# A change to a kernel

A Trainium2 kernel in raw Bass. Each change is traced through the code before it is run; then its result is given, and at the end why.

## The inputs

From the reference program:

~~~python
kernel_name = 'mk_seq_postln_d1_jaxref_r4_7253f3'
~~~

The reference program's inputs, by name, type and shape:

~~~text
L0_attn_x: float32 [8, 1024, 256]
L0_attn_Wq: float32 [256, 256]
L0_attn_bq: float32 [256]
L0_attn_Wk: float32 [256, 256]
L0_attn_bk: float32 [256]
L0_attn_Wv: float32 [256, 256]
L0_attn_bv: float32 [256]
L0_attn_Wo: float32 [256, 256]
L0_attn_bo: float32 [256]
L0_attn_ln_g: float32 [256]
L0_attn_ln_b: float32 [256]
L0_ffn_ln1_g: float32 [256]
L0_ffn_ln1_b: float32 [256]
L0_ffn_w1: float32 [1024, 256]
L0_ffn_b1: float32 [1024]
L0_ffn_ln2_g: float32 [1024]
L0_ffn_ln2_b: float32 [1024]
L0_ffn_w2: float32 [256, 1024]
L0_ffn_b2: float32 [256]
~~~

## The kernel

This version passes the check below. Parts that the changes do not touch are left out, as marked.

~~~python
from contextlib import ExitStack
import numpy as np
import concourse.bass as bass
from concourse import mybir
F32 = mybir.dt.float32
F32R = mybir.dt.float32r
ALU = mybir.AluOpType
ACT = mybir.ActivationFunctionType
AX_X = mybir.AxisListType.X
P = 128
EPS = 1e-5
ROUNDER = 1.5 * 2.0 ** 23
VEC = {}
# ... lines 14 to 16 left out
    VEC[_name] = (_at, _n)
    _at += _n
NVEC = _at
# ... lines 20 to 23 left out
def both_halves(nc, x_tok, x_chan, wq, wk, wv, wo, w1, w2, vecs_d, rows_d, ident_d, mask_d, x1_scratch, out):
    NB, _, T, C = x_tok.shape
# ... lines 26 to 30 left out
    GROUP = 4
    NG = T // GROUP
    HALF = N // 2
    F = w1.shape[2]
    FC = F // P
    RW = C + P
    TB = 4
    TOK = TB * P
    NK = NB * T // TB
# ... lines 40 to 44 left out
    DEPTH = 4
# ... lines 46 to 49 left out
    with ExitStack() as ctx:
        def sb(name, shape, dt=F32):
            return ctx.enter_context(nc.sbuf_tensor(name, shape, dt))
        def sem(name):
            return ctx.enter_context(nc.semaphore(name))
        ring = ctx.enter_context(nc.psum_tensor("ring", [P, 4, 512], F32))
        ff_yps = ctx.enter_context(nc.psum_tensor("qps_sps_aps_then_y", [P, TB, 512], F32))
        qps, sps, aps = ff_yps[:, 0], ff_yps[:, 1], ff_yps[:, 2:4]
# ... lines 58 to 63 left out
        bias1 = sb("bias1", [P, FC])
# ... lines 65 to 71 left out
        vparts = sb("vparts", [P, NVEC, 2], F32R)
# ... lines 73 to 109 left out
        nhalf = sb("nhalf", [P, T])
        fence = sb("fence", [P, 1])
        tern_bias = sb("tern_bias", [P, 3])
        ff_xn = sb("ff_xn", [P, TB, C])
        ff_g_hi = sb("ff_g_hi", [P, FC], F32R)
        ff_flat, ff_g_safe, ff_g_all, ff_g_inv, ff_rho, ff_sig = (sb(n, [P, FC]) for n in
# ... lines 116 to 118 left out
        ff_bnZ, ff_mvZ, ff_veZ, ff_rsZ = sb("ff_bnZ", [P, TB, 6]), sb("ff_mvZ", [P, TB, 2]), sb("ff_veZ", [P, TB]), sb("ff_rsZ", [P, TB])
        ff_nmr = sb("ff_nmr", [P, TB])
        ff_sums = sb("ff_sums", [P, TB])
        ff_nmu = sb("ff_nmu", [P, TB])
        ff_msq = sb("ff_msq", [P, TB])
# ... lines 124 to 129 stand in the diff
        w_raw = dying("w_raw", [P, 4, CH, C])
        xc = dying("xc", [P, CH, N])
        more = dying("more", [P, XB * TB * (C + 1) - 2 * CH * N])
        xc_hi, xc_lo, qw = [None] * 2, [None] * 2, [None] * 2
        xc_hi[0] = dying("xc_hi0", [P, CH, N], F32R)
        xc_lo[0] = dying("xc_lo0", [P, CH, N], F32R)
        more = dying("more_w2", [P, 2 * FC])
        for par in range(2):
            qw[par] = dying(f"qw{par}", [P, T, C])
# ... lines 139 to 145 left out
        t2 = sb("t2_over_xc_hi0", [P, FC, C], F32R)
        ff_w2 = sb("ff_w2_over_xc_lo0", [P, FC, C + 2], F32R)
# ... lines 148 to 151 left out
        ff_sq = sb("ff_sq_over_ek_et_hi", [P, FC, TOK])
        ff_z = sb("ff_z_over_et_lo", [P, 2, TB, C])
# ... lines 154 to 171 left out
        f_round, f_top, f_tern, f_bias, f_rows, f_bsum, f_out = (
            sem(s) for s in ("f_round", "f_top", "f_tern", "f_bias", "f_rows", "f_bsum", "f_out"))
# ... lines 174 to 199 left out
        ff_y_mm = sem("ff_y_mm")
        ff_sum_p, ff_sum_d = sem("ff_sum_p"), sem("ff_sum_d")
        ff_r_tr, ff_r_sum, ff_r_mean, ff_r_sq, ff_r_var, ff_r_eps, ff_r_rstd, ff_r_gain = (
# ... lines 203 to 208 stand in the diff
        def vec(name, c):
            return vecs[:, VEC[name][0] + c:VEC[name][0] + c + 1]
        def s_cols(c):
            return (0, P) if c == 0 else (C, RW)
        def q_bank(v):
            return aps[:, 1] if v % 2 == 0 else qps
        def m_cols(c):
            return (P, RW) if c == 0 else (0, C)
        f_tern_out = [t1[:].rearrange("p a f -> p (a f)"), t2[:].rearrange("p m c -> p (m c)")]
# ... lines 218 to 231 left out
        def _(sp):
            sp.dma_start(w_raw[:, 0], wq).then_inc(w_in[0], 16)
            sp.dma_start(rows[:, 0], rows_d[:, 0]).then_inc(bq_in, 16)
            for h in range(2):
                sp.dma_start(xc[:, :, h * HALF:(h + 1) * HALF], x_chan[0][:, :, h * HALF:(h + 1) * HALF]
                             ).then_inc(first_in[h], 16)
            sp.dma_start(w_raw[:, 1], wk).then_inc(w_in[1], 16)
            sp.dma_start(vecs[:], vecs_d).then_inc(v_in, 16)
            for n, w in ((2, wv), (3, wo)):
                sp.dma_start(w_raw[:, n], w).then_inc(w_in[n], 16)
            def chan_load(b):
                if not 0 <= b < NB:
                    return
                sp.wait_ge(xc_lo_ok, CH * b)
                sp.dma_start(xc[:], x_chan[b]).then_inc(xc_in, 16)
            def tok_load(b):
                if not 0 <= b < NB:
                    return
                wait_for(sp, z_ok, T * (b - 1))
                sp.dma_start(xt[:, b % 2], x_tok[b]).then_inc(xt_in[b % 2], 16)
            def store(b):
                if not 0 <= b < NB:
                    return
                for g in range(NG):
                    sp.wait_ge(x1_ok, T * b + GROUP * (g + 1))
                    sp.dma_start(x1_scratch[b, :, g * GROUP:(g + 1) * GROUP], z[:, g * GROUP:(g + 1) * GROUP]
                                 ).then_inc(x1_out, 16)
            def ff_load(k):
                sp.dma_start(ff_x1[:, k % XB], x1_scratch[k // 2, :, (k % 2) * TB:(k % 2 + 1) * TB]
                             ).then_inc(ff_x1_in[k % XB], 16)
            def ff_load_over(k):
                sp.wait_ge(ff_n_ok, TB * (k - XB + 1))
                sp.wait_ge(ff_x1c_ok, PIECES * (k - XB + 1))
                ff_load(k)
            def ff_store(k):
                dst = out[k // 2, :, (k % 2) * TB:(k % 2 + 1) * TB]
                sp.wait_ge(ff_o_ok, TB * (k + 1))
                sp.dma_start(dst, ff_z[:, k % 2]).then_inc(ff_o_out[k % 2], 16)
            chan_load(1)
            sp.dma_start(xt[:, 0], x_tok[0]).then_inc(xt_in[0], 16)
            sp.dma_start(ident[:], ident_d).then_inc(m_in, 16)
            sp.dma_start(mask[:], mask_d).then_inc(m_in, 16)
            sp.dma_start(rows[:, 1:], rows_d[:, 1:]).then_inc(rows_in, 16)
            for b in range(NB):
# ... lines 276 to 278 left out
                if b == 0:
                    sp.wait_ge(rows_mm, 1)
                    sp.dma_start(f_raw, w1.rearrange("p a f -> p (a f)")).then_inc(f_in, 16)
                if b == 3:
                    sp.wait_ge(f_tern, 4)
                    sp.dma_start(f_raw, w2.rearrange("p a f -> p (a f)")).then_inc(f_in, 16)
            sp.wait_ge(x1_out, 16 * NG * (NB - 2))
            sp.wait_ge(f_tern, 8)
            sp.wait_ge(xc_lo_ok, CH * NB)
# ... lines 288 to 292 left out
            sp.wait_ge(x1_out, 16 * NG * NB)
            for k in range(1, NK):
                if k >= 2:
                    ff_store(k - 2)
# ... lines 297 to 305 stand in the diff
            for n, value in enumerate((ROUNDER + 1.0, 2.0, -1.0)):
                nc.gpsimd.memset(tern_bias[:, n:n + 1], value).then_inc(half_ok, 1)
            def chan_lo(b, c):
                if not 1 <= b < NB:
# ... lines 310 to 315 left out
            def tok_lo(b, g):
                if not 0 <= b < NB:
                    return
                ts = slice(g * GROUP, (g + 1) * GROUP)
                pool.wait_ge(xt_hi_ok, b + 1)
                wait_for(pool, xe_mm, b)
                nc.gpsimd.tensor_tensor(xt_lo[:, ts], xt[:, b % 2, ts], xt_hi[:, ts].bitcast(F32), ALU.subtract
                                        ).then_inc(xt_lo_ok, 1)
                pool.wait_ge(xt_lo_ok, NG * b + g + 1)
            def tok_c(b, g):
                if not 0 <= b < NB:
                    return
                ts = slice(g * GROUP, (g + 1) * GROUP)
# ... lines 329 to 331 left out
                nc.gpsimd.tensor_tensor(xt[:, b % 2, ts], xt[:, b % 2, ts],
                                        c_row[:].rearrange("p (o c) -> p o c", o=1).to_broadcast([P, GROUP, C]),
                                        ALU.add).then_inc(xt_c_ok, 1)
                pool.wait_ge(xt_c_ok, NG * b + g + 1)
            def q_normalise(b, g):
# ... lines 337 to 340 left out
                nc.gpsimd.tensor_tensor(
                    v, v, qinv[:, g].rearrange("p (h o) -> p h o", o=1).to_broadcast([P, GROUP * HEADS, D]),
                    ALU.mult).then_inc(q_norm, 1)
                pool.wait_ge(q_norm, NG * b + g + 1)
            def attention_rstd(b, g):
                if not 0 <= b < NB:
                    return
                gs = slice(g * GROUP, (g + 1) * GROUP)
                pool.wait_ge(a_var, T * b + GROUP * (g + 1))
                nc.gpsimd.tensor_tensor(veA[:, gs], mvA[:, gs, 1], eps[:, gs], ALU.add).then_inc(a_eps, 1)
                pool.wait_ge(a_eps, NG * b + g + 1)
                nc.gpsimd.tensor_tensor(rsA[:, gs], veA[:, gs], nhalf[:, gs], ALU.pow).then_inc(a_rstd, 1)
            def norm_rstd(b, g):
                if not 0 <= b < NB:
                    return
                gs = slice(g * GROUP, (g + 1) * GROUP)
                n = NG * b + g + 1
                pool.wait_ge(z_sq, T * b + GROUP * (g + 1))
                nc.gpsimd.tensor_tensor(vaZ[:, gs], zss[:, gs], inv_c[:, gs], ALU.mult).then_inc(z_var, 1)
                pool.wait_ge(z_var, n)
                nc.gpsimd.tensor_tensor(veZ[:, gs], vaZ[:, gs], eps[:, gs], ALU.add).then_inc(z_eps, 1)
                pool.wait_ge(z_eps, n)
                nc.gpsimd.tensor_tensor(rsZ[:, gs], veZ[:, gs], nhalf[:, gs], ALU.pow).then_inc(z_rstd, 1)
                pool.wait_ge(z_rstd, n)
                nc.gpsimd.tensor_tensor(nmr[:, gs], znm[:, gs], rsZ[:, gs], ALU.mult).then_inc(z_fin, 1)
                nc.gpsimd.tensor_tensor(vaZ[:, gs], vaZ[:, gs], rsZ[:, gs], ALU.mult).then_inc(z_fin, 1)
                pool.wait_ge(z_fin, 4 * n - 2)
                nc.gpsimd.tensor_tensor(vaZ[:, gs], vaZ[:, gs], rsZ[:, gs], ALU.mult).then_inc(z_fin, 1)
                pool.wait_ge(z_fin, 4 * n - 1)
                nc.gpsimd.tensor_tensor(z[:, gs, C], vaZ[:, gs], eps[:, gs], ALU.add).then_inc(z_fin, 1)
            def ternary_round(n):
                pool.wait_ge(f_scale, n + 1)
                for j in range(4):
                    nc.gpsimd.tensor_scalar(f_quarter(j), f_quarter(j), wscale[:, n:n + 1], ROUNDER, ALU.mult, ALU.add
                                            ).then_inc(f_round, 1)
                    pool.wait_ge(f_round, 4 * n + j + 1)
            def ff_norm_rstd(k):
                if not 0 <= k < NK:
# ... lines 379 to 381 left out
                nc.gpsimd.tensor_tensor(ff_rs1[:], ff_x1[:, k % XB, :, C], nhalf[:, 0:TB], ALU.pow).then_inc(ff_n_rstd, 1)
            def ff_hidden_rstd(k):
                if not 0 <= k < NK:
                    return
                pool.wait_ge(ff_r_eps, k + 1)
                nc.gpsimd.tensor_tensor(ff_rsH[:], ff_var[:], nhalf[:, 0:TB], ALU.pow).then_inc(ff_r_rstd, 1)
            def ff_out_rstd(k):
                if not 0 <= k < NK:
# ... lines 390 to 392 left out
                nc.gpsimd.tensor_tensor(ff_rsZ[:], ff_veZ[:], nhalf[:, 0:TB], ALU.pow).then_inc(ff_z_rstd, 1)
            def ff_keep_residual(k, piece):
                if not 0 <= k < NK:
                    return
                n = TB // PIECES
                ts = slice(piece * n, (piece + 1) * n)
                pool.wait_ge(ff_x1_in[k % XB], 16 * (k // XB + 1))
# ... lines 400 to 405 stand in the diff
            def ff_square_sum(k, m):
                if not 0 <= k < NK:
                    return
                pool.wait_ge(ff_sq_ok, FC * k + m + 1)
                if m > 1:
                    pool.wait_ge(ff_sum_p, P_ADDS * k + m - 1)
                else:
                    wait_for(pool, ff_sum_d, D_ADDS * k)
                a = ff_sq[:, 0] if m == 1 else ff_accp[:]
                nc.gpsimd.tensor_tensor(ff_accp[:], a, ff_sq[:, m], ALU.add).then_inc(ff_sum_p, 1)
            nc.gpsimd.memset(inv_c[:], 1.0 / C).then_inc(half_ok, 1)
            nc.gpsimd.memset(eps[:], EPS).then_inc(half_ok, 1)
# ... lines 418 to 454 left out
            ff_square_sum(0, 1)
            ff_square_sum(0, 2)
            ff_square_sum(0, 3)
            attention_rstd(NB - 1, 0)
            ff_square_sum(0, 4)
            ff_square_sum(0, 5)
# ... lines 461 to 463 left out
            ff_square_sum(1, 1)
            ff_square_sum(1, 2)
# ... lines 466 to 468 left out
            ff_square_sum(1, 3)
            ff_square_sum(1, 4)
            ff_square_sum(1, 5)
            ff_norm_rstd(4)
            norm_rstd(NB - 1, 1)
            ff_keep_residual(2, 0)
            ff_keep_residual(2, 1)
            ff_square_sum(2, 1)
# ... lines 477 to 483 stand in the diff
                ff_norm_rstd(k + 1)
                ff_keep_residual(k - 1, 0)
                ff_keep_residual(k - 1, 1)
                ff_square_sum(k - 1, 1)
# ... lines 488 to 493 stand in the diff
                if not 1 <= b < NB:
                    return
                act.wait_ge(xc_in, 16 * b)
# ... lines 497 to 502 left out
            def fold_wo():
                act.wait_ge(w_in[3], 16)
                act.wait_ge(v_in, 16)
                for c in range(CH):
                    nc.scalar.activation(lnb_wo[:, c], w_raw[:, 3, c], ACT.Copy, scale=vec("ln_b", c)
                                         ).then_inc(w_scaled, 1)
                act.wait_ge(w_scaled, CH)
                for c in range(CH):
                    nc.scalar.activation(w_raw[:, 3, c], w_raw[:, 3, c], ACT.Copy, scale=vec("ln_g", c)
# ... lines 512 to 525 left out
            def k_exponent(b, c):
# ... lines 527 to 531 left out
                nc.scalar.activation(ek[:, c], ring[:, 2 * c:2 * c + 2].rearrange("p a n -> p (a n)"),
                                     ACT.Exp, bias=kbias[:, c:c + 1], accum_out=esum[:, c:c + 1]
# ... lines 534 to 578 left out
            def normalise(b, g):
# ... lines 580 to 582 left out
                for t in range(g * GROUP, (g + 1) * GROUP):
                    nc.scalar.activation(z[:, t, 0:C], z[:, t, 0:C], ACT.Identity, bias=nmr[:, t:t + 1],
                                         scale=rsZ[:, t:t + 1]).then_inc(x1_ok, 1)
# ... lines 586 to 601 left out
            def ternary_out(n, j):
# ... lines 603 to 605 left out
                nc.scalar.activation(f_tern_out[n][:, j * 512:(j + 1) * 512], f_quarter(j), ACT.Identity,
                                     bias=tern_bias[:, 2:3]).then_inc(f_tern, 1)
            def ff_ht_high(k, c):
# ... lines 609 to 611 left out
                wait_for(act, ff_h_mm, FC * (k - 1))
                nc.scalar.activation(ff_ht_hi[:, k % 2, c], ff_ht_bank(k, c), ACT.Copy, scale=ff_gain1[:, c:c + 1]
                                     ).then_inc(ff_ht_hi_ok, 1)
            def ff_gelu(k, m):
                if not 0 <= k < NK:
                    return
                act.wait_ge(ff_h_mm, FC * k + m + 1)
                if k == 0 and m == 0:
                    act.wait_ge(f_out, 1)
# ... lines 621 to 638 left out
            def scale_w2():
                act.wait_ge(ff_g_step, 1)
                act.wait_ge(f_tern, 8)
                for m in range(FC):
                    nc.scalar.activation(ff_w2[:, m, 0:C], t2[:, m].bitcast(F32), ACT.Copy,
                                         scale=ff_g_hi[:, m:m + 1].bitcast(F32)).then_inc(ff_w2_ok, 1)
            def ff_normalise_out(k, ts):
# ... lines 646 to 648 left out
                for t in ts:
                    nc.scalar.activation(ff_z[:, k % 2, t], ff_z[:, k % 2, t], ACT.Identity, bias=ff_nmr[:, t:t + 1],
                                         scale=ff_rsZ[:, t:t + 1]).then_inc(ff_o_ok, 1)
# ... lines 652 to 805 left out
            ff_ht_high(3, 0)
            ff_gelu(2, 2)
            ff_square_and_high(2, 2)
            ff_ht_high(3, 1)
# ... lines 810 to 816 stand in the diff
                ff_gelu(k - 1, 6)
                ff_square_and_high(k - 1, 5)
                ff_square_and_high(k - 1, 6)
                ff_gelu(k - 1, 7)
# ... lines 821 to 826 left out
                ff_gelu(k, 2)
                ff_square_and_high(k, 2)
                ff_normalise_out(k - 3, (0, 1))
                ff_ht_high(k + 1, 1)
# ... lines 831 to 836 stand in the diff
            nc.vector.memset(part[:].bitcast(F32), 2.0 / P).then_inc(consts, 1)
            def split_lo(out, full, hi):
                return nc.vector.tensor_tensor(out, full, hi.bitcast(F32), ALU.subtract)
            def weight_low(n):
# ... lines 841 to 844 left out
            def split_vectors():
                dve.wait_ge(v_in, 16)
                nc.vector.tensor_copy(vparts[:, :, 0], vecs[:]).then_inc(v_hi_ok, 1)
                dve.wait_ge(v_hi_ok, 1)
                split_lo(vparts[:, :, 1], vecs[:], vparts[:, :, 0]).then_inc(v_ready, 1)
# ... lines 850 to 855 left out
            def q_centre(b, v):
# ... lines 857 to 859 left out
                nc.vector.tensor_tensor(
                    qw[b % 2][:, 2 * v:2 * v + 2].rearrange("p t (h d) -> p (t h) d", d=D),
                    q_bank(v).rearrange("p (h d) -> p h d", d=D),
                    qmx[:, v % 2].rearrange("p (h o) -> p h o", o=1).to_broadcast([P, 2 * HEADS, D]),
                    ALU.subtract).then_inc(q_sub, 1)
            def q_denominator(b, g):
# ... lines 866 to 868 left out
                nc.vector.tensor_reduce(qsum[:, g], qw[b % 2][:, g * GROUP:(g + 1) * GROUP].rearrange(
                    "p t (h d) -> p (t h) d", d=D), AX_X, ALU.add).then_inc(q_sum, 1)
# ... lines 871 to 875 left out
            def ternary_scales(n):
                dve.wait_ge(f_sum, n + 1)
                nc.vector.tensor_scalar(wmean[:, n:n + 1], aps[:, 0, 0:1], 1.0 / (C * F), 1e-5, ALU.mult, ALU.max
# ... lines 879 to 883 left out
                if n == 0:
                    g1 = VEC["ln1_g"][0]
                    dve.wait_ge(f_step, 1)
                    nc.vector.tensor_scalar(ff_gain1[:], vecs[:, g1:g1 + CH], wstep[:, 0:1], None, ALU.mult
                                            ).then_inc(ff_gain_ok, 1)
            def folded_bias():
                dve.wait_ge(f_bias, 1)
                nc.vector.tensor_reduce(bsum[:], qps[:, 0:2 * FC].rearrange("p (m o) -> p m o", o=2), AX_X, ALU.add
                                        ).then_inc(f_bsum, 1)
                dve.wait_ge(f_bsum, 1)
                nc.vector.scalar_tensor_tensor(
                    out=bias1[:], in0=bsum[:], scalar=wstep[:, 0:1],
                    in1=vecs[:, VEC["b1"][0]:VEC["b1"][0] + FC], op0=ALU.mult, op1=ALU.add).then_inc(f_out, 1)
            def folded_rows():
                dve.wait_ge(f_rows, 1)
                nc.vector.tensor_copy(ff_u_row[:], qps[:, 0:C]).then_inc(f_out, 1)
                nc.vector.scalar_tensor_tensor(
                    out=ff_c_row[:], in0=qps[:, C:2 * C], scalar=wstep[:, 1:2], in1=rows[:, ROW["b2"]],
                    op0=ALU.mult, op1=ALU.add).then_inc(f_out, 1)
# ... lines 903 to 914 left out
            def state(b):
# ... lines 916 to 919 left out
                for c in range(CH):
                    nc.vector.scalar_tensor_tensor(
                        out=s_f[:, c], in0=sps[:, c * C + c * P:c * C + (c + 1) * P], scalar=einv[:, c:c + 1],
                        in1=rows[:, ROW["bv"], c * P:(c + 1) * P], op0=ALU.mult, op1=ALU.add).then_inc(s_norm, 1)
                dve.wait_ge(s_norm, CH * (b + 1))
                for c in range(CH):
                    s0, s1 = s_cols(c)
                    nc.vector.tensor_tensor(r_f[:, c, s0:s1], s_f[:, c], mask[:], ALU.mult).then_inc(s_mask, 1)
                dve.wait_ge(s_mask, CH * (b + 1))
                for c in range(CH):
                    s0, s1 = s_cols(c)
                    nc.vector.tensor_reduce(srow[:, c:c + 1], r_f[:, c, s0:s1], AX_X, ALU.add).then_inc(s_sum, 1)
                dve.wait_ge(s_sum, CH * (b + 1))
                nc.vector.tensor_scalar(nmean[:], srow[:], -1.0 / C, None, ALU.mult).then_inc(s_mean, 1)
# ... lines 934 to 939 left out
            def projected(b):
# ... lines 941 to 944 left out
                for c in range(CH):
                    m0, m1 = m_cols(c)
                    nc.vector.scalar_tensor_tensor(
                        out=r_f[:, c, m0:m1], in0=u_row[:], scalar=nmean[:, c:c + 1],
                        in1=sps[:, c * C:(c + 1) * C], op0=ALU.mult, op1=ALU.add).then_inc(m_cent, 1)
# ... lines 950 to 954 left out
            def out_variance(b, g):
                if not 0 <= b < NB:
                    return
                ts = range(g * GROUP, (g + 1) * GROUP)
# ... lines 959 to 961 left out
                for t in ts:
                    nc.vector.bn_aggr(mvA[:, t], bnA[:, t]).then_inc(a_var, 1)
            def residual(b, g):
# ... lines 965 to 969 left out
                for t in range(g * GROUP, (g + 1) * GROUP):
                    nc.vector.scalar_tensor_tensor(
                        out=z[:, t, 0:C], in0=z[:, t, 0:C], scalar=rsA[:, t:t + 1],
                        in1=xt[:, b % 2, t], op0=ALU.mult, op1=ALU.add, accum_out=zsum[:, t:t + 1]).then_inc(z_ok, 1)
                gs = slice(g * GROUP, (g + 1) * GROUP)
                dve.wait_ge(z_ok, T * b + GROUP * (g + 1))
                nc.vector.tensor_scalar(znm[:, gs], zsum[:, gs], -1.0 / C, None, ALU.mult).then_inc(z_mean, 1)
# ... lines 977 to 1006 left out
            def ff_split_gain():
# ... lines 1008 to 1012 left out
                nc.vector.tensor_tensor(ff_g_safe[:], ff_g_hi[:].bitcast(F32), ff_flat[:], ALU.add).then_inc(ff_g_step, 1)
                nc.vector.tensor_tensor(ff_g_all[:], g, ff_flat[:], ALU.add).then_inc(ff_g_step, 1)
# ... lines 1015 to 1017 left out
                nc.vector.tensor_tensor(ff_rho[:], ff_g_all[:], ff_g_inv[:], ALU.mult).then_inc(ff_g_step, 1)
# ... lines 1019 to 1021 left out
                nc.vector.tensor_scalar(ff_sig[:], ff_flat[:], -1.0 / F, None, ALU.mult).then_inc(ff_g_step, 1)
# ... lines 1023 to 1036 left out
            def ff_ht_low(k, c):
# ... lines 1038 to 1040 left out
                nc.vector.scalar_tensor_tensor(
                    out=ff_ht_lo[:, k % 2, c], in0=ff_ht_bank(k, c), scalar=ff_gain1[:, c:c + 1],
                    in1=ff_ht_hi[:, k % 2, c].bitcast(F32), op0=ALU.mult, op1=ALU.subtract).then_inc(ff_ht_lo_ok, 1)
            def ff_act_low(k, m):
                if not 0 <= k < NK:
                    return
                dve.wait_ge(ff_hi_ok, FC * k + m + 1)
                nc.vector.scalar_tensor_tensor(
                    out=ff_a_lo[:, m % DEPTH], in0=ff_bank(k, m), scalar=ff_rho[:, m:m + 1],
                    in1=ff_a_hi[:, m % DEPTH].bitcast(F32), op0=ALU.mult, op1=ALU.subtract).then_inc(ff_lo_ok, 1)
            def ff_square_sum(k, m):
                if not 0 <= k < NK:
                    return
                dve.wait_ge(ff_sq_ok, FC * k + m + 1)
                wait_for(dve, ff_r_tr, k)
                if k == 0:
                    dve.wait_ge(xe_mm, NB)
                nc.vector.tensor_tensor(ff_accd[:], ff_sq[:, m - 1], ff_sq[:, m], ALU.add).then_inc(ff_sum_d, 1)
            def ff_square_total(k):
                if not 0 <= k < NK:
                    return
                dve.wait_ge(ff_sum_d, D_ADDS * (k + 1) - 1)
                dve.wait_ge(ff_sum_p, P_ADDS * (k + 1))
                nc.vector.tensor_tensor(ff_accd[:], ff_accd[:], ff_accp[:], ALU.add).then_inc(ff_sum_d, 1)
            def ff_hidden_mean(k):
                if not 0 <= k < NK:
                    return
                dve.wait_ge(ff_y_mm, FC * (k + 1))
                nc.vector.tensor_reduce(ff_nmu[:], ff_yps[:, :, C:C + 2], AX_X, ALU.add).then_inc(ff_r_mean, 1)
                dve.wait_ge(ff_r_mean, k + 1)
            def ff_centre_y(k, ts):
                if not 0 <= k < NK:
                    return
                for t in ts:
                    nc.vector.scalar_tensor_tensor(
                        out=ff_yc[:, t], in0=ff_u_row[:], scalar=ff_nmu[:, t:t + 1], in1=ff_yps[:, t, 0:C],
                        op0=ALU.mult, op1=ALU.add).then_inc(ff_yc_ok, 1)
            def ff_hidden_stats(k):
                if not 0 <= k < NK:
                    return
                dve.wait_ge(ff_r_tr, k + 1)
                nc.vector.tensor_reduce(ff_sums[:], ff_sum_bank(k).rearrange("p (t n) -> p t n", n=P), AX_X, ALU.add
                                        ).then_inc(ff_r_sum, 1)
                nc.vector.tensor_tensor(ff_msq[:], ff_nmu[:], ff_nmu[:], ALU.mult).then_inc(ff_r_sq, 1)
                dve.wait_ge(ff_r_sum, k + 1)
                dve.wait_ge(ff_r_sq, k + 1)
                nc.vector.scalar_tensor_tensor(out=ff_var[:], in0=ff_sums[:], scalar=1.0 / F, in1=ff_msq[:],
                                               op0=ALU.mult, op1=ALU.subtract).then_inc(ff_r_var, 1)
                dve.wait_ge(ff_r_var, k + 1)
                nc.vector.tensor_scalar(ff_var[:], ff_var[:], 0.0, EPS, ALU.max, ALU.add).then_inc(ff_r_eps, 1)
            def ff_residual_gain(k):
                if not 0 <= k < NK:
                    return
                dve.wait_ge(ff_r_rstd, k + 1)
                nc.vector.tensor_scalar(ff_gain[:], ff_rsH[:], wstep[:, 1:2], None, ALU.mult).then_inc(ff_r_gain, 1)
                dve.wait_ge(ff_r_gain, k + 1)
                dve.wait_ge(ff_yc_ok, TB * (k + 1))
                wait_for(dve, ff_o_out[k % 2], 16 * (k // 2))
            def ff_residual(k, ts):
                if not 0 <= k < NK:
                    return
                for t in ts:
                    dve.wait_ge(ff_x1c_ok, PIECES * k + t * PIECES // TB + 1)
                    nc.vector.scalar_tensor_tensor(
                        out=ff_z[:, k % 2, t], in0=ff_yc[:, t], scalar=ff_gain[:, t:t + 1], in1=ff_x1c[:, k % 2, t],
                        op0=ALU.mult, op1=ALU.add).then_inc(ff_z_ok, 1)
            def ff_out_stats(k, ts):
                if not 0 <= k < NK:
                    return
                for t in ts:
                    dve.wait_ge(ff_z_ok, TB * k + t + 1)
                    nc.vector.bn_stats(ff_bnZ[:, t], ff_z[:, k % 2, t]).then_inc(ff_z_stat, 1)
            def ff_out_variance(k):
                if not 0 <= k < NK:
                    return
                dve.wait_ge(ff_z_stat, TB * (k + 1))
                nc.vector.memset(fence[:], 0.0)
                for t in range(TB):
# ... lines 1119 to 1124 stand in the diff
                dve.wait_ge(ff_z_rstd, k + 1)
                wait_for(dve, ff_o_ok, TB * k)
                nc.vector.scalar_tensor_tensor(out=ff_nmr[:], in0=ff_mvZ[:, :, 0], scalar=-1.0, in1=ff_rsZ[:],
                                               op0=ALU.mult, op1=ALU.mult).then_inc(ff_z_nmr, 1)
# ... lines 1129 to 1138 left out
            for h in range(2):
                half = slice(h * HALF, (h + 1) * HALF)
# ... lines 1141 to 1154 left out
            def folded_rows_out():
                dve.wait_ge(rows_mm, 1)
                nc.vector.tensor_copy(u_row[:], sps[:, 0:C]).then_inc(rows_ok, 1)
                nc.vector.tensor_tensor(c_row[:], aps[:, 0, 0:C], rows[:, ROW["bo"]], ALU.add).then_inc(rows_ok, 1)
# ... lines 1159 to 1211 left out
            state(NB - 2)
            q_inverse(NB - 1, 0)
            state_low(NB - 2)
# ... lines 1215 to 1221 stand in the diff
            q_inverse(NB - 1, 1)
            product_stats(NB - 2, 1)
            product_stats(NB - 2, 2)
# ... lines 1225 to 1247 left out
            ff_ht_low(0, 1)
            ff_norm_apply(1, (0, 1))
            ff_norm_apply(1, (2, 3))
# ... lines 1251 to 1256 stand in the diff
            product_stats(NB - 1, 3)
            ff_act_low(0, 0)
            product_stats(NB - 1, 4)
            product_stats(NB - 1, 5)
            ff_act_low(0, 1)
# ... lines 1262 to 1265 left out
            ff_act_low(0, 2)
# ... lines 1267 to 1269 left out
            ff_act_low(0, 3)
            out_variance(NB - 1, 1)
            ff_act_low(0, 4)
            ff_act_low(0, 5)
            ff_act_low(0, 6)
            residual(NB - 1, 0)
            ff_act_low(0, 7)
            ff_square_sum(0, 7)
            ff_square_total(0)
            ff_act_low(1, 0)
            ff_act_low(1, 1)
            ff_ht_low(2, 0)
            ff_hidden_mean(0)
            ff_act_low(1, 2)
            ff_centre_y(0, (0, 1))
            ff_centre_y(0, (2, 3))
# ... lines 1286 to 1292 stand in the diff
                ff_act_low(k, 3)
                ff_act_low(k, 4)
                ff_out_variance(k - 2)
                ff_residual_gain(k - 1)
                ff_act_low(k, 5)
                ff_residual(k - 1, (0, 1))
                ff_out_stats(k - 1, (0, 1))
                ff_act_low(k, 6)
                ff_act_low(k, 7)
                ff_square_sum(k, 7)
                ff_out_shift(k - 2)
                ff_square_total(k)
                ff_residual(k - 1, (2, 3))
                ff_act_low(k + 1, 0)
                ff_act_low(k + 1, 1)
                ff_ht_low(k + 2, 0)
                ff_hidden_mean(k)
                ff_act_low(k + 1, 2)
                ff_centre_y(k, (0, 1))
# ... lines 1312 to 1317 stand in the diff
            pe.wait_ge(bq_ready, 2)
            pe.wait_ge(w_ready[0], 1)
            def folded_wo_rows():
                pe.wait_ge(w_ready[3], 1)
                for dst, src in ((sps[:, 0:C], w_raw[:, 3]), (aps[:, 0, 0:C], lnb_wo[:])):
                    for c in range(CH):
                        last = nc.tensor.matmul(dst, ones[:], src[:, c], start=(c == 0), stop=(c == CH - 1))
                last.then_inc(rows_mm, 1)
            def weight_sums(n):
                pe.wait_ge(f_abs, 2 * n + 2)
                pe.wait_ge(y_out, T * (3 * n) + 7)
                for h in range(2):
                    last = nc.tensor.matmul(aps[:, 0, 0:1], ones[:], wabs[:, n, h:h + 1], start=(h == 0), stop=(h == 1))
                last.then_inc(f_sum, 1)
            def ternary_bias():
                pe.wait_ge(v_ready, 1)
                pe.wait_ge(f_tern, 4)
                pe.wait_ge(q_sub, PAIRS * NB)
                j = VEC["ln1_b"][0]
                for m in range(FC):
                    for c in range(CH):
                        last = nc.tensor.matmul(qps[:, 2 * m:2 * m + 2], t1[:, c, m * P:(m + 1) * P],
# ... lines 1340 to 1357 stand in the diff
                if b == 0:
                    pe.wait_ge(xc_lo_ok, 1 + v // 2)
                elif v == 0:
                    pe.wait_ge(xc_lo_ok, CH * (b + 1))
                    wait_for(pe, y_out, T * (b - 2))
                wait_for(pe, q_sub, PAIRS * b + v - 1)
                nc.tensor.matmul(q_bank(v), part[:], bq_parts[:].rearrange("p a c -> p (a c)"), start=True, stop=False,
                                 skip_group_check=True)
                for h in range(2):
                    ts = slice((2 * v + h) * P, (2 * v + h + 1) * P)
                    out = q_bank(v)[:, h * C:(h + 1) * C]
                    for c in range(CH):
                        for k, (a, w) in enumerate(split3(xc_hi[b % 2][:, c, ts], xc_lo[b % 2][:, c, ts],
                                                          w_hi[:, 0, c], w_lo[:, 0, c])):
                            last = nc.tensor.matmul(out, a, w, start=False, stop=(c == CH - 1 and k == 2),
                                                    skip_group_check=True)
                last.then_inc(q_mm, 1)
# ... lines 1375 to 1377 left out
            def k_product(b, m, h):
# ... lines 1379 to 1383 left out
                for c in range(CH):
                    ms, ns = slice(m * P, (m + 1) * P), slice(h * 512, (h + 1) * 512)
                    for w, a in split3(w_hi[:, 1, c, ms], w_lo[:, 1, c, ms],
                                       xc_hi[b % 2][:, c, ns], xc_lo[b % 2][:, c, ns]):
                        last = nc.tensor.matmul(ring[:, 2 * m + h], w, a, start=(n == 0), stop=(n == 5))
                        n += 1
                if h == 1:
                    last.then_inc(k_mm, 1)
            def state_product(b):
# ... lines 1393 to 1397 left out
                for d in range(CH):
                    for a in range(CH):
                        ds = slice(d * P, (d + 1) * P)
                        for k, (l, r) in enumerate(split3(xe_hi[:, a, ds], xe_lo[:, a, ds],
                                                          w_hi[:, 2, a], w_lo[:, 2, a])):
                            last = nc.tensor.matmul(sps[:, d * C:(d + 1) * C], l, r,
                                                    start=(d == 0 and a == 0 and k == 0),
                                                    stop=(a == CH - 1 and k == 2), skip_group_check=True)
                last.then_inc(s_mm, 1)
            def state_transpose(b):
# ... lines 1408 to 1410 left out
                for c in range(CH):
                    s0, s1 = s_cols(c)
                    last = nc.tensor.transpose(sps[:, c * P:(c + 1) * P], r_f[:, c, s0:s1], ident[:])
                last.then_inc(st_tr, 1)
            def state_project(b):
# ... lines 1416 to 1418 left out
                for c in range(CH):
                    for k, (l, r) in enumerate(split3(st_hi[:, c], st_lo[:, c], w_hi[:, 3, c], w_lo[:, 3, c])):
                        last = nc.tensor.matmul(sps[:, c * C:(c + 1) * C], l, r, start=(c == 0 and k == 0),
                                                stop=(k == 2), skip_group_check=True)
                last.then_inc(m_mm, 1)
            def attend(b, t):
# ... lines 1425 to 1438 left out
                ts = slice(t * P, (t + 1) * P)
                for c in range(CH):
                    out = aps[:, t % 2, c * P:c * P + RW]
                    for k, (l, r) in enumerate(split3(pt_hi[:, c, ts], pt_lo[:, c, ts],
                                                      r_hi[:, c], r_lo[:, c])):
                        last = nc.tensor.matmul(out, l, r, start=(c == 0 and k == 0),
                                                stop=(c == CH - 1 and k == 2), skip_group_check=True)
                last.then_inc(ap_mm, 1)
            def state_sum(b, n):
# ... lines 1448 to 1454 left out
                for t in (2 * n, 2 * n + 1):
                    for a in range(CH):
                        as_ = slice(a * P, (a + 1) * P)
                        for k, (x, e) in enumerate(split3(xt_hi[:, t, as_], xt_lo[:, t, as_],
                                                          et_hi[:, t], et_lo[:, t])):
                            last = nc.tensor.matmul(
                                sps[:, a * C:(a + 1) * C], x, e, start=(t == 0 and a == 0 and k == 0),
                                stop=(t == T - 1 and k == 2), skip_group_check=True)
                if n == PAIRS - 1:
                    last.then_inc(xe_mm, 1)
            def q_transposes(b, n):
# ... lines 1466 to 1472 left out
                for j in range(GROUP):
                    last = nc.tensor.transpose(ring[:, n, j * P:(j + 1) * P],
                                               qw[b % 2][:, g * GROUP + j, c * P:(c + 1) * P], ident[:])
                last.then_inc(pt_tr, 1)
            def e_transposes(b, n):
# ... lines 1478 to 1481 left out
                for h in range(2):
                    for c in range(CH):
                        t = 2 * n + h
                        last = nc.tensor.transpose(ring[:, n, h * C + c * P:h * C + (c + 1) * P],
                                                   ek[:, c, t * P:(t + 1) * P], ident[:])
                last.then_inc(et_tr, 1)
            def ff_bank_free(k, m):
                pe.wait_ge(ff_hi_ok, FC * k + m + 1)
                pe.wait_ge(ff_lo_ok, FC * k + m + 1)
            def ff_transposes(k, c):
# ... lines 1492 to 1506 left out
                for t in range(TB):
                    last = nc.tensor.transpose(ff_ht_bank(k, c)[:, t * P:(t + 1) * P], ff_xn[:, t, c * P:(c + 1) * P],
                                               ident[:])
                last.then_inc(ff_ht_tr, 1)
            def ff_sum_transposes(k):
# ... lines 1512 to 1518 left out
                for t in range(TB):
                    last = nc.tensor.transpose(ff_sum_bank(k)[:, t * P:(t + 1) * P], ff_accd[:, t * P:(t + 1) * P],
                                               ident[:])
                last.then_inc(ff_r_tr, 1)
            def ff_first(k, m):
# ... lines 1524 to 1561 left out
                for c in range(CH):
                    for j, h in enumerate((ff_ht_hi, ff_ht_lo)):
                        mm = nc.tensor.matmul(ff_bank(k, m), t1[:, c, m * P:(m + 1) * P], h[:, k % 2, c],
                                              start=(c == 0 and j == 0), stop=(c == CH - 1 and j == 1))
                mm.then_inc(ff_h_mm, 1)
            def ff_second(k, m):
                if not 0 <= k < NK:
                    return
                if k == 0 and m == 0:
                    pe.wait_ge(ff_w2_ok, FC)
                    pe.wait_ge(ff_s_ok, 2)
                pe.wait_ge(ff_hi_ok, FC * k + m + 1)
                pe.wait_ge(ff_lo_ok, FC * k + m + 1)
                for t in range(TB):
                    if m == 0:
                        wait_for(pe, ff_yc_ok, TB * (k - 1) + t + 1)
                    if k == 0 and m == 0:
                        if t == 0:
                            pe.wait_ge(q_sub, PAIRS * NB)
                            pe.wait_ge(f_out, 3)
# ... lines 1582 to 1585 left out
                    for j, a in enumerate((ff_a_hi, ff_a_lo)):
                        last = nc.tensor.matmul(ff_yps[:, t, 0:C + 2], a[:, m % DEPTH, t * P:(t + 1) * P], ff_w2[:, m],
                                                start=(m == 0 and j == 0), stop=(m == FC - 1 and j == 1))
                last.then_inc(ff_y_mm, 1)
# ... lines 1590 to 1626 left out
            k_product(NB - 1, 0, 1)
            state_product(NB - 2)
            k_product(NB - 1, 1, 0)
            state_transpose(NB - 2)
# ... lines 1631 to 1637 stand in the diff
            attend(NB - 2, 2)
            attend(NB - 2, 3)
            q_transposes(NB - 1, 1)
            attend(NB - 2, 4)
# ... lines 1642 to 1650 left out
            e_transposes(NB - 1, 3)
            state_sum(NB - 1, 1)
            state_sum(NB - 1, 2)
            state_sum(NB - 1, 3)
# ... lines 1655 to 1661 stand in the diff
            ff_transposes(1, 0)
            ff_first(0, 2)
            attend(NB - 1, 0)
# ... lines 1665 to 1689 left out
            for k in range(1, NK + 1):
# ... lines 1691 to 1710 left out
def program(nc, a, out):
    NB, _, T, C = a["x_tok"].shape
# ... lines 1713 to 1716 left out
def kernel(**inputs):
# ... lines 1718 to 1721 left out
    B, N, C = x.shape
    T = N // P
# ... lines 1724 to 1729 left out
    vec_of = {"bk": "L0_attn_bk", "ln_g": "L0_attn_ln_g", "ln_b": "L0_attn_ln_b", "ln1_g": "L0_ffn_ln1_g",
              "ln1_b": "L0_ffn_ln1_b", "b1": "L0_ffn_b1", "ln2_g": "L0_ffn_ln2_g", "ln2_b": "L0_ffn_ln2_b"}
# ... lines 1732 to 1751 left out
~~~

## The check

Each version is built for the chip and then run in the instruction-level simulator with its race detector on. The run must end, and the outputs must be finite and agree with the reference within bounds. A version can fail by a data race, a semaphore race, a deadlock, NaN or inf, wrong values, a read of memory that it has not written, or a refusal by the build. The simulator fills memory that was never written with NaN and refuses most reads of bytes that still belong to an earlier tile. The race detector takes semaphore waits and drains, with what follows from them, as order. Queue order serves between TensorE's matmuls and transposes, except in the row-tile case below; on another engine it does not order a compute instruction's write after an earlier compute instruction's read, whatever the distance. It also counts as data races, when nothing orders them, two engines on one PSUM bank and 32-partition quadrant, reads included; two matmuls from different row tiles of one tiling mode into one bank and quadrant; and two Pool instructions in which different Q7 cores both read or both write the same 16 partitions, the cores being counted from each operand's start partition. A wait on an engine's compute instruction covers its earlier compute instructions. Most reads of SBUF or PSUM bytes last written under another tensor's name are refused, padding included.

## Change 1, to the kernel above

~~~diff
--- before.py
+++ after.py
@@ -124,6 +124,8 @@
         ff_var = sb("ff_var", [P, TB])
         ff_rsH = sb("ff_rsH", [P, TB])
         ff_gain = sb("ff_gain", [P, TB])
+        l_ve, l_rs, l_shift = sb("l_ve", [P, TB]), sb("l_rs", [P, TB]), sb("l_shift", [P, TB])
+        l_mv = sb("l_mv", [P, TB, 2])
         early = ExitStack()
         def dying(name, shape, dt=F32):
             return early.enter_context(nc.sbuf_tensor(name, shape, dt))
@@ -203,6 +205,7 @@
             sem(s) for s in ("ff_r_tr", "ff_r_sum", "ff_r_mean", "ff_r_sq", "ff_r_var", "ff_r_eps", "ff_r_rstd", "ff_r_gain"))
         ff_yc_ok, ff_z_ok, ff_z_stat, ff_z_var, ff_z_eps, ff_z_rstd, ff_z_nmr, ff_o_ok = (
             sem(s) for s in ("ff_yc_ok", "ff_z_ok", "ff_z_stat", "ff_z_var", "ff_z_eps", "ff_z_rstd", "ff_z_nmr", "ff_o_ok"))
+        l_eps, l_rstd, l_nmr, l_act, l_dve = (sem(s) for s in ("l_eps", "l_rstd", "l_nmr", "l_act", "l_dve"))
         ff_o_out = [sem(f"ff_o_out{n}") for n in range(2)]
         P_ADDS = POOL_SQ - 1
         D_ADDS = FC - POOL_SQ
@@ -297,9 +300,14 @@
                 if k + XB < NK:
                     ff_load_over(k + XB)
             ff_store(NK - 2)
-            ff_store(NK - 1)
-            for par in range(2):
-                sp.wait_ge(ff_o_out[par], 8 * NK)
+            for g in range(2):
+                sp.wait_ge(l_act, g + 2)
+                if g == 1:
+                    sp.wait_ge(l_dve, 1)
+                sp.dma_start(out[NB - 1, :, T - TB + 2 * g:T - TB + 2 * g + 2], ff_z[:, (NK - 1) % 2, 2 * g:2 * g + 2]
+                             ).then_inc(ff_o_out[(NK - 1) % 2], 16)
+            sp.wait_ge(ff_o_out[0], 8 * NK)
+            sp.wait_ge(ff_o_out[1], 8 * NK + 16)
         @block.gpsimd
         def _(pool):
             nc.gpsimd.memset(nhalf[:], -0.5).then_inc(half_ok, 1)
@@ -400,6 +408,7 @@
                 wait_for(pool, ff_z_ok, TB * (k - 1))
                 if k == 0:
                     pool.wait_ge(xe_mm, NB)
+                    pool.wait_ge(f_out, 3)
                 nc.gpsimd.tensor_tensor(ff_x1c[:, k % 2, ts], ff_x1[:, k % XB, ts, 0:C],
                                         ff_c_row[:].rearrange("p (o c) -> p o c", o=1).to_broadcast([P, n, C]),
                                         ALU.add).then_inc(ff_x1c_ok, 1)
@@ -477,7 +486,7 @@
             ff_square_sum(2, 2)
             ff_hidden_rstd(1)
             ff_square_sum(2, 3)
-            for k in range(4, NK + 4):
+            for k in range(4, NK + 3):
                 ff_square_sum(k - 2, 4)
                 ff_out_rstd(k - 4)
                 ff_square_sum(k - 2, 5)
@@ -488,6 +497,10 @@
                 ff_square_sum(k - 1, 2)
                 ff_hidden_rstd(k - 2)
                 ff_square_sum(k - 1, 3)
+            for g in range(2):
+                pool.wait_ge(l_eps, g + 1)
+                nc.gpsimd.tensor_tensor(l_rs[:, 2 * g:2 * g + 2], l_ve[:, 2 * g:2 * g + 2], nhalf[:, 0:2], ALU.pow
+                                        ).then_inc(l_rstd, 1)
         @block.scalar
         def _(act):
             def chan_hi(b):
@@ -810,7 +823,7 @@
             ff_gelu(2, 3)
             normalise(NB - 1, 1)
             ff_gelu(2, 4)
-            for k in range(3, NK + 3):
+            for k in range(3, NK + 2):
                 ff_square_and_high(k - 1, 3)
                 ff_square_and_high(k - 1, 4)
                 ff_gelu(k - 1, 5)
@@ -831,6 +844,10 @@
                 ff_normalise_out(k - 3, (2, 3))
                 ff_gelu(k, 3)
                 ff_gelu(k, 4)
+            for n in range(3):
+                act.wait_ge(l_nmr, n // 2 + 1)
+                nc.scalar.activation(ff_z[:, (NK - 1) % 2, n], ff_z[:, (NK - 1) % 2, n], ACT.Identity,
+                                     bias=l_shift[:, n:n + 1], scale=l_rs[:, n:n + 1]).then_inc(l_act, 1)
         @block.vector
         def _(dve):
             nc.vector.memset(ones[:], 1.0).then_inc(consts, 1)
@@ -1119,6 +1136,19 @@
                     nc.vector.bn_aggr(ff_mvZ[:, t], ff_bnZ[:, t]).then_inc(ff_z_var, 1)
                 dve.wait_ge(ff_z_var, TB * (k + 1))
                 nc.vector.tensor_scalar(ff_veZ[:], ff_mvZ[:, :, 1], EPS, None, ALU.add).then_inc(ff_z_eps, 1)
+            def last_variance(g):
+                ts = slice(2 * g, 2 * g + 2)
+                dve.wait_ge(ff_z_stat, TB * (NK - 1) + 2 * g + 2)
+                nc.vector.memset(fence[:], 0.0)
+                for n in range(2 * g, 2 * g + 2):
+                    nc.vector.bn_aggr(l_mv[:, n], ff_bnZ[:, n]).then_inc(ff_z_var, 1)
+                dve.wait_ge(ff_z_var, TB * (NK - 1) + 2 * g + 2)
+                nc.vector.tensor_scalar(l_ve[:, ts], l_mv[:, ts, 1], EPS, None, ALU.add).then_inc(l_eps, 1)
+            def last_shift(g):
+                ts = slice(2 * g, 2 * g + 2)
+                dve.wait_ge(l_rstd, g + 1)
+                nc.vector.scalar_tensor_tensor(out=l_shift[:, ts], in0=l_mv[:, ts, 0], scalar=-1.0, in1=l_rs[:, ts],
+                                               op0=ALU.mult, op1=ALU.mult).then_inc(l_nmr, 1)
             def ff_out_shift(k):
                 if not 0 <= k < NK:
                     return
@@ -1215,7 +1245,6 @@
             folded_bias()
             projected(NB - 2)
             projected_low(NB - 2)
-            folded_rows()
             k_maximum(NB - 1, 1)
             ff_sum_columns()
             product_stats(NB - 2, 0)
@@ -1251,6 +1280,7 @@
             state_low(NB - 1)
             projected(NB - 1)
             projected_low(NB - 1)
+            folded_rows()
             product_stats(NB - 1, 0)
             product_stats(NB - 1, 1)
             product_stats(NB - 1, 2)
@@ -1286,7 +1316,7 @@
             ff_ht_low(2, 1)
             residual(NB - 1, 1)
             ff_hidden_stats(0)
-            for k in range(1, NK + 2):
+            for k in range(1, NK - 1):
                 ff_norm_apply(k + 2, (0, 1))
                 ff_norm_apply(k + 2, (2, 3))
                 ff_out_stats(k - 2, (2, 3))
@@ -1312,6 +1342,39 @@
                 ff_centre_y(k, (2, 3))
                 ff_ht_low(k + 2, 1)
                 ff_hidden_stats(k)
+            ff_out_stats(NK - 3, (2, 3))
+            ff_act_low(NK - 1, 3)
+            ff_act_low(NK - 1, 4)
+            ff_out_variance(NK - 3)
+            ff_residual_gain(NK - 2)
+            ff_act_low(NK - 1, 5)
+            ff_residual(NK - 2, (0, 1))
+            ff_out_stats(NK - 2, (0, 1))
+            ff_act_low(NK - 1, 6)
+            ff_act_low(NK - 1, 7)
+            ff_square_sum(NK - 1, 7)
+            ff_out_shift(NK - 3)
+            ff_square_total(NK - 1)
+            ff_residual(NK - 2, (2, 3))
+            ff_hidden_mean(NK - 1)
+            ff_hidden_stats(NK - 1)
+            ff_centre_y(NK - 1, (0, 1))
+            ff_centre_y(NK - 1, (2, 3))
+            ff_out_stats(NK - 2, (2, 3))
+            ff_out_variance(NK - 2)
+            ff_residual_gain(NK - 1)
+            ff_residual(NK - 1, (0, 1))
+            ff_out_stats(NK - 1, (0, 1))
+            ff_out_shift(NK - 2)
+            last_variance(0)
+            ff_residual(NK - 1, (2, 3))
+            ff_out_stats(NK - 1, (2, 3))
+            last_variance(1)
+            last_shift(0)
+            last_shift(1)
+            dve.wait_ge(l_nmr, 2)
+            nc.vector.tensor_scalar(ff_z[:, (NK - 1) % 2, 3], ff_z[:, (NK - 1) % 2, 3], l_rs[:, 3:4], l_shift[:, 3:4],
+                                    ALU.mult, ALU.add).then_inc(l_dve, 1)
         @block.tensor
         def _(pe):
             pe.wait_ge(consts, 2)
@@ -1340,18 +1403,20 @@
                                                 vparts[:, j + c], start=(m == 0 and c == 0), stop=(c == CH - 1),
                                                 skip_group_check=True)
                 last.then_inc(f_bias, 1)
-            def ternary_rows():
-                pe.wait_ge(f_tern, 8)
-                pe.wait_ge(f_bsum, 1)
-                for h, name in enumerate(("ln2_g", "ln2_b")):
-                    for m in range(FC):
-                        for piece in range(2):
-                            j = VEC[name][0] + m
-                            last = nc.tensor.matmul(
-                                qps[:, h * C:(h + 1) * C], vparts[:, j, piece:piece + 1].to_broadcast([P, P]),
-                                t2[:, m], start=(h == 0 and m == 0 and piece == 0),
-                                stop=(m == FC - 1 and piece == 1), skip_group_check=True)
-                last.then_inc(f_rows, 1)
+            def ternary_rows(first, last):
+                if first == 0:
+                    pe.wait_ge(f_tern, 8)
+                    pe.wait_ge(f_bsum, 1)
+                for n in range(first, last):
+                    h, m = n // FC, n % FC
+                    for piece in range(2):
+                        j = VEC[("ln2_g", "ln2_b")[h]][0] + m
+                        mm = nc.tensor.matmul(
+                            qps[:, h * C:(h + 1) * C], vparts[:, j, piece:piece + 1].to_broadcast([P, P]),
+                            t2[:, m], start=(n == 0 and piece == 0),
+                            stop=(m == FC - 1 and piece == 1), skip_group_check=True)
+                if last == 2 * FC:
+                    mm.then_inc(f_rows, 1)
             def q_product(b, v):
                 if not 0 <= b < NB:
                     return
@@ -1631,7 +1696,7 @@
             ternary_bias()
             state_project(NB - 2)
             k_product(NB - 1, 1, 1)
-            ternary_rows()
+            ternary_rows(0, 4)
             attend(NB - 2, 0)
             q_transposes(NB - 1, 0)
             attend(NB - 2, 1)
@@ -1655,7 +1720,9 @@
             ff_transposes(0, 0)
             ff_transposes(0, 1)
             state_product(NB - 1)
+            ternary_rows(4, 12)
             state_transpose(NB - 1)
+            ternary_rows(12, 16)
             ff_first(0, 0)
             state_project(NB - 1)
             ff_first(0, 1)
~~~

### Trace

1. Hunks in order.
- New tiles l_ve, l_rs, l_shift [P,4] and l_mv [P,4,2]; new semaphores l_eps, l_rstd, l_nmr, l_act, l_dve.
- SP: the last store becomes two DMAs of two token tiles each, on ff_o_out[1]; final waits are 8*NK and 8*NK+16.
- Pool: ff_keep_residual(0, ·) gains a wait for f_out 3. The loop loses its last trip, and a tail of two pows into l_rs is added.
- ACT: the loop loses its last trip; a tail normalises ff_z slots 0, 1, 2.
- DVE: last_variance and last_shift are defined; folded_rows moves from the NB-2 section to after projected_low(NB-1). The loop ends at k=NK-2, and an unrolled ending follows.
- PE: ternary_rows is split into (0,4), (4,12), (12,16), in bank qps.

2. Sizes. ff_act_low runs m to 7, so FC=8 and 2*FC=16. NK = NB*T/TB, and `k // 2` indexes the batch, so T=8, NK=2*NB is even and NK-1 is odd. The tiles add 16+16+16+32 = 80 bytes per partition, which is small. The total number of semaphores cannot be formed from the printed lines, and five are added.

3. Does the split ternary_rows keep its sum? Old order: h, then m, then piece. New n runs 0..15 with h=n//8 and m=n%8, giving the same sequence. `start=(n == 0 and piece == 0)` clears the bits of bank 0 once. At n=8 columns C:2C have clear bits and overwrite. Stops fall at m=7, piece 1, as before. The last call has last=16 and increments f_rows once through `mm`, the final matmul.

4. Does any matmul clear bank 0 between the pieces? By the PSUM page of the Trainium skill, a first_mm clears the whole 2 KiB bank, so only another writer of the same bank matters. qps is ff_yps[:,0]. Between the pieces, attend writes aps (banks 2 and 3), state_product, state_transpose and state_sum write sps (bank 1), and the transposes write ring. The partial sum survives.

5. Does another engine touch bank 0 meanwhile? folded_bias read it, and `pe.wait_ge(f_bsum, 1)` at first==0 closes that. folded_rows reads after f_rows. f_out 3 covers both of its reads before ff_second overwrites. The moving t2 is covered by f_tern 8 at first==0, and no printed line rewrites t2 or vparts. No bank conflict follows.

6. Can the moved folded_rows block? It waits f_rows 1. PE issues state_transpose(NB-1), ternary_rows(12,16), ff_first(0,0), state_project(NB-1). DVE's projected(NB-1) needs state_project, so f_rows lies before what DVE has already waited for. PE waits on f_out only in ff_second, which is later. ACT's gelu needs `f_out, 1`, given by folded_bias, whose place is kept.

7. Who reads ff_c_row and ff_u_row? ff_keep_residual on Pool reads ff_c_row, and xe_mm NB no longer follows folded_rows. The added `pool.wait_ge(f_out, 3)` orders it for k=0, and later k come after on the same queue behind that wait. ff_centre_y reads ff_u_row after ff_y_mm, which PE posts after f_out 3. folded_rows reads wstep and rows; rows is also read by state(NB-1) shortly before, so its bytes are still alive at about that point.

8. Can the new Pool wait make a cycle? DVE before folded_rows needs ff_norm_apply(1), hence Pool's ff_norm_rstd(1). The steady loop places ff_norm_rstd(k+1) before ff_keep_residual(k-1), which would put rstd(1) and rstd(2) ahead of residual 0. The prologue that holds these calls is left out (lines 418 to 454). Attention work of NB-1 on Pool that feeds the state precedes xe_mm NB, already awaited there. attention_rstd(NB-1,0) is printed after the square sums and serves residual(NB-1,0), later than folded_rows. No cycle shows in printed lines.

9. Trip counts. ACT k=3..NK+1: at k=NK+1 it runs normalise_out(NK-2), so ff_o_ok reaches TB*(NK-1), what ff_store(NK-2) waits for. The dropped trip held only normalise_out(NK-1) in printed lines. Pool k=4..NK+2: k=NK+1 gives square sums 4, 5 of NK-1 and hidden_rstd(NK-1), and k=NK+2 gives out_rstd(NK-2). DVE's first trip is unchanged, a middle trip too, and the last is k=NK-2, which also does ff_act_low(NK-1, 0..2). The unrolled part continues with act_low(NK-1, 3).

10. Does the reordering around hidden_stats(NK-1) break reuse? hidden_mean(NK-1) writes ff_nmu; its old reader ff_centre_y(NK-2) is covered by the yc_ok wait TB*(NK-1) in residual_gain(NK-2). Its own `ff_r_mean` wait then covers residual(NK-2,(2,3)), which read ff_yc and ff_gain, before centre_y and the next gain overwrite them. ff_var: Pool's read for NK-2 was awaited through ff_r_rstd. hidden_stats now precedes centre_y, so it needs ff_r_tr NK without the last yc_ok. The waits of ff_sum_transposes are left out; the only printed PE wait on ff_yc_ok is in ff_second, which is guarded out for k=NK.

11. DVE statistics. out_stats(NK-2,(2,3)) brings ff_z_stat to TB*(NK-1). out_variance(NK-2) follows; ff_mvZ's reader out_shift(NK-3) precedes those awaited stats, and ff_veZ's Pool reader was awaited by z_rstd. ff_z_var is then TB*(NK-1) and awaited. out_stats(NK-1,(0,1)) may therefore overwrite ff_bnZ 0:2, and slots 2:4 later likewise. last_variance(0) waits stat +2, increments var to +2 and waits +2; last_variance(1) goes to +4 for both. The fence memsets are separated by those stat waits. l_mv is separate from ff_mvZ, so out_shift(NK-2) is undisturbed.

12. Pool order against DVE order: hidden_rstd(NK-1), out_rstd(NK-2), then l_rs g=0, 1. DVE produces r_eps NK, z_eps NK-1, l_eps 1, 2 and consumes in the same order. DVE asks for r_rstd NK before z_rstd NK-1, before l_rstd. It closes. residual_gain(NK-1) waits ff_o_out[1] at 8*NK-16, the stores of 1..NK-3. That needs out_shift(NK-3), already issued.

13. l_shift: last_shift waits l_rstd g+1, reads l_mv (awaited by z_var) and l_rs. ACT n=0,1 waits l_nmr 1, n=2 waits l_nmr 2. That wait covers DVE's earlier bn_stats and residual writes of the slot, and Pool's l_rs through DVE's own wait. DVE slot 3 waits l_nmr 2, which covers l_shift column 3 and the bn_stats read. Operands are SBUF fp32 with [P,1] scalars sharing a dtype, legal on DVE and ACT.

14. Store: g=0 waits l_act 2 (slots 0,1), g=1 waits l_act 3 and l_dve 1 (slots 2,3). Destination out[NB-1,:,4:6] and 6:8, matching k=NK-1. ff_o_out[1] ends at 16*(NK/2-1)+32 = 8*NK+16; parity 0 at 8*NK. Two DMAs share the semaphore, but only the full total is awaited, which the DMA page of the Trainium skill makes safe. The earlier wait at 8*NK-16 precedes both issues through l_act.

15. Weighing: no printed line fails. The riskiest access is Pool's read of ff_c_row after folded_rows moved, closed by `pool.wait_ge(f_out, 3)`; its residue is the unseen Pool prologue, where a cycle would be a deadlock. The tail's in-place normalise is closed by l_nmr. The forecast is a pass.

Verdict before the run: it passes the check (chance of passing: 85 in 100).

### Result

The version passed the check. It also gave the right result on a Trainium2 chip.

## Why change 1 passed

A near version failed with a data race:

~~~text
RaceCondition: Single-core race (core 0)
WRITE(ff_mvZ) without proper synchronization with prior op READ(ff_mvZ) which is DVE instruction #1219, but this WRITE is only synchronized with DVE instructions through #1218.
Prior Instruction I-5380 : DVE TensorScalarPtr wait:S[ff_o_ok]>=56 out=[dt.float32@ff_nmr_set:[[4, 128], [1, 4]]] in=[dt.float32@ff_mvZ_set:[[8, 128], [2, 4]], -1, dt.float32@ff_rsZ_set:[[4, 128], [1, 4]]] op0=AluOpType.mult reverse0=False op1=AluOpType.mult reverse1=False apply_transpose=False is_tensor_scalar_addr=False is_scalar_tensor_tensor=True is_tensor_tensor_scan=False negate_second_output=False  update:S[ff_z_nmr]++1
[cut]
~~~

From that version to this one:

~~~diff
--- before.py
+++ after.py
@@ -126,4 +126,5 @@
         ff_gain = sb("ff_gain", [P, TB])
         l_ve, l_rs, l_shift = sb("l_ve", [P, TB]), sb("l_rs", [P, TB]), sb("l_shift", [P, TB])
+        l_mv = sb("l_mv", [P, TB, 2])
         early = ExitStack()
         def dying(name, shape, dt=F32):
@@ -1141,11 +1142,11 @@
                 nc.vector.memset(fence[:], 0.0)
                 for n in range(2 * g, 2 * g + 2):
-                    nc.vector.bn_aggr(ff_mvZ[:, n], ff_bnZ[:, n]).then_inc(ff_z_var, 1)
+                    nc.vector.bn_aggr(l_mv[:, n], ff_bnZ[:, n]).then_inc(ff_z_var, 1)
                 dve.wait_ge(ff_z_var, TB * (NK - 1) + 2 * g + 2)
-                nc.vector.tensor_scalar(l_ve[:, ts], ff_mvZ[:, ts, 1], EPS, None, ALU.add).then_inc(l_eps, 1)
+                nc.vector.tensor_scalar(l_ve[:, ts], l_mv[:, ts, 1], EPS, None, ALU.add).then_inc(l_eps, 1)
             def last_shift(g):
                 ts = slice(2 * g, 2 * g + 2)
                 dve.wait_ge(l_rstd, g + 1)
-                nc.vector.scalar_tensor_tensor(out=l_shift[:, ts], in0=ff_mvZ[:, ts, 0], scalar=-1.0, in1=l_rs[:, ts],
+                nc.vector.scalar_tensor_tensor(out=l_shift[:, ts], in0=l_mv[:, ts, 0], scalar=-1.0, in1=l_rs[:, ts],
                                                op0=ALU.mult, op1=ALU.mult).then_inc(l_nmr, 1)
             def ff_out_shift(k):
~~~

The tail could most easily have broken at `last_variance(0)`, issued right after `ff_out_shift(NK - 2)`. That shift reads `ff_mvZ[:, :, 0]`. The next DVE wait is `ff_z_stat` at `TB * (NK - 1) + 2`, met by `ff_out_stats(NK - 1, (0, 1))`, which stands before the shift. So nothing awaited covers the shift's read.

The line that keeps this right is `nc.vector.bn_aggr(l_mv[:, n], ff_bnZ[:, n])`: the last token tiles' statistics go to a buffer that `ff_out_shift` never reads. `last_shift` reads `l_mv` after `ff_z_var` was awaited.

The near version wrote `ff_mvZ[:, n]` there. Its message names the prior read with `wait:S[ff_o_ok]>=56`. `wait_for(dve, ff_o_ok, TB * k)` with TB=4 gives k=14, and this is NK-2 if NK=16, a value not printed. The write was synchronised only through #1218, likely the last `bn_stats` of that group, while the read is #1219. The write's own id is cut; it is likely the first `bn_aggr` of `last_variance(0)`.

The deciding rule is the check's: queue order on DVE does not order a write after an earlier read.

The trace in hindsight. The forecast was right. Step 11 decided it: it placed `last_variance(0)` behind the stat wait and closed the hazard with "l_mv is separate from ff_mvZ, so out_shift(NK-2) is undisturbed". Step 15 ranked Pool's `ff_c_row` read as the riskiest instead; the near run failed at the statistics buffer.



Step 8 rested on a guess about the left-out Pool prologue, and step 10 on left-out waits of `ff_sum_transposes`. The pass settles both doubts in the simulator: no deadlock and no reported race. The semaphore count left open in step 2 is settled too, since the version built and also ran correctly on the chip.

To carry over. When the last trip of a pipelined DVE loop is unrolled and reordered, check for each small buffer it rewrites whether a wait before the write covers the buffer's last reader, as one met by that reader itself or by a later compute instruction of its engine does; if not, a buffer of its own removes the hazard.
